# A change to a kernel

A Trainium2 kernel in Tile for eight cores. Each change is traced through the code before it is run; then its result is given, and at the end why.

## The inputs

From the reference program:

~~~python
kernel_name = 'mk_sandwich_d1_jaxref_r4_b7be8c'
~~~

The reference program's inputs, by name, type and shape, before any split over the cores:

~~~text
L0_attn_x: bfloat16 [2, 4096, 256]
L0_attn_W_in: bfloat16 [1024, 256]
L0_attn_W_x: bfloat16 [34, 512]
L0_attn_W_dt: bfloat16 [512, 1]
L0_attn_b_dt: bfloat16 [512]
L0_attn_A_log: bfloat16 [512, 16]
L0_attn_B_bias: bfloat16 [16]
L0_attn_C_bias: bfloat16 [16]
L0_attn_B_norm_w: bfloat16 [16]
L0_attn_C_norm_w: bfloat16 [16]
L0_attn_rope_freqs: bfloat16 [8]
L0_attn_D: bfloat16 [512]
L0_attn_W_out: bfloat16 [256, 512]
L0_ffn_ln1_g: bfloat16 [256]
L0_ffn_ln1_b: bfloat16 [256]
L0_ffn_w1: bfloat16 [1024, 256]
L0_ffn_b1: bfloat16 [1024]
L0_ffn_ln2_g: bfloat16 [1024]
L0_ffn_ln2_b: bfloat16 [1024]
L0_ffn_w2: bfloat16 [256, 1024]
L0_ffn_b2: bfloat16 [256]
~~~

## The kernel

This version passes the check below. Parts that the changes do not touch are left out, as marked.

~~~python
import contextlib
import numpy as np
import concourse.bass as bass
from concourse import mybir
A = mybir.AluOpType
F = mybir.ActivationFunctionType
bf = mybir.dt.bfloat16
f32 = mybir.dt.float32
i32 = mybir.dt.int32
X = mybir.AxisListType.X
ENG = mybir.EngineType
NT = 9
NC = 1088
NP = 1090
SBS = [(0, 6), (6, 9)]
E1B = 7
HEAT = (3, 5)
HALO = [48, 24, 24, 24] + [12] * 12
DECAY = 16.7
PIECES = [(64, 576), (576, 1088), (0, 64)]
def col(t):
    return 0 if t == 0 else 64 + 128 * (t - 1)
def input_shard_spec():
    return {}
def kernel(tc, ins, outs):
    nc = tc.nc
    V, S, G, T = nc.vector, nc.scalar, nc.gpsimd, nc.tensor
    out = outs[0][:, :, :].flatten_outer_dims()
    x = ins["L0_attn_x"][:, :, :].flatten_outer_dims()
    tab = np.zeros((8, 128, 10), np.float32)
    for r in range(8):
        tab[r, :, 0] = 1.0 if r % 4 == 0 else 0.0
        tab[r, :, 1] = 1.0 - tab[r, :, 0]
        for q in range(8):
            tab[r, :, 2 + q] = 1.0 if q // 4 == r // 4 and q < r else 0.0
    ftab = nc.inline_tensor(tab, name="ftab")
    pid = nc.sync.partition_id()
    es = contextlib.ExitStack()
    P = es.enter_context(tc.sbuf_pool(name="P", bufs=1))
    DR = es.enter_context(tc.tile_pool(name="DR", bufs=1, space=bass.MemoryType.DRAM))
    QF = es.enter_context(tc.sbuf_pool(name="QF", bufs=1))
    fs = contextlib.ExitStack()
    FP = fs.enter_context(tc.sbuf_pool(name="FP", bufs=1))
    F2 = fs.enter_context(tc.sbuf_pool(name="F2", bufs=3))
    PF = fs.enter_context(tc.psum_pool(name="PF", bufs=7))
    PW = fs.enter_context(tc.psum_pool(name="PW", bufs=1))
    def mm():
        return PF.tile([128, 512], f32, name="mm", tag="mm")
    def mmb():
        return PF.tile([128, 1024], bf, name="mmb", tag="mm")
    xt = P.tile([128, NT, 256], bf, name="xt")
# ... lines 52 to 56 left out
    fl = P.tile([128, 10], f32, name="fl")
    nc.sync.dma_start(out=fl[:], in_=ftab[bass.ds(pid, 1), :, :].rearrange("o p f -> (o p) f"))
    def vec(name, n, pool=P, eng=nc.sync):
        t = pool.tile([128, n], bf, name="v_" + name)
        eng.dma_start(out=t[:], in_=ins[name][:].rearrange("(c p) -> p c", p=128))
        return t
    def bc(name, o, eng=nc.sync):
        a = ins[name][:]
        eng.dma_start(out=o, in_=a.unsqueeze(0).to_broadcast([128, a.shape[0]]))
    Alog = FP.tile([128, 4, 16], bf, name="Alog")
    nc.scalar.dma_start(out=Alog[:], in_=ins["L0_attn_A_log"][:, :].rearrange("(c p) s -> p c s", p=128))
    WinT = FP.tile([128, 2, 1024], bf, name="WinT")
    nc.scalar.dma_start_transpose(WinT[:], ins["L0_attn_W_in"][:, :])
    w1T = FP.tile([128, 2, 1024], bf, name="w1T")
    w2T = FP.tile([128, 8, 256], bf, name="w2T")
    WoT = P.tile([128, 4, 256], bf, name="WoT")
# ... lines 73 to 75 left out
    wxn = FP.tile([34, 512], bf, name="wxn")
    nc.gpsimd.dma_start(out=wxn[:], in_=ins["L0_attn_W_x"][:, :])
    wdt = FP.tile([128, 4], bf, name="wdt")
# ... lines 79 to 85 left out
    bias32 = FP.tile([128, 32], bf, name="bias32")
    nw32 = FP.tile([128, 32], bf, name="nw32")
    bc("L0_attn_B_bias", bias32[:, 0:16])
    bc("L0_attn_C_bias", bias32[:, 16:32])
    bc("L0_attn_B_norm_w", nw32[:, 0:16])
    bc("L0_attn_C_norm_w", nw32[:, 16:32])
    frq = FP.tile([128, 8], bf, name="frq")
    bc("L0_attn_rope_freqs", frq[:])
    Dd = vec("L0_attn_D", 4, FP)
    b2b = FP.tile([128, 256], bf, name="b2b")
    bc("L0_ffn_b2", b2b[:])
    ident = P.tile([128, 128], bf, name="ident")
    onesb = P.tile([128, 128], bf, name="onesb")
    V.memset(onesb[:], 1.0)
    G.affine_select(out=ident[:], in_=onesb[:], pattern=[[1, 128]], compare_op=A.is_equal, fill=0.0, base=0, channel_multiplier=-1)
    mhalf = P.tile([128, 32], f32, name="mhalf")
    V.memset(mhalf[:], -0.5)
    phalf = P.tile([128, 32], f32, name="phalf")
    V.memset(phalf[:], 0.5)
    onesf = P.tile([128, 128], f32, name="onesf")
    V.memset(onesf[:], 1.0)
    o512f = FP.tile([128, 128], f32, name="o512f")
    V.memset(o512f[:], 1.0 / 512)
    tri = FP.tile([128, 128], f32, name="tri")
    G.affine_select(out=tri[:], in_=onesf[:], pattern=[[1, 128]], compare_op=A.is_ge, fill=0.0, base=0, channel_multiplier=-1)
    ntop = FP.tile([128, 128], f32, name="ntop")
    V.memset(ntop[:], 0.0)
    V.memset(ntop[0:64, :], -1.0)
    o512 = FP.tile([128, 1], bf, name="o512")
    V.memset(o512[:], 1.0 / 512)
    xz = FP.tile([128, 256], bf, name="xz")
    V.memset(xz[:], 0.0)
    o1024 = P.tile([128, 128], bf, name="o1024")
    V.memset(o1024[:], 1.0 / 1024)
    xp = P.tile([128, 4, NP], bf, name="xp")
    sz = P.tile([128, 4, NP], bf, name="sz")
    dt16 = P.tile([128, 4, NP], bf, name="dt16")
    at = ax = QF.tile([128, 4, NP], bf, name="at", tag="qa")
    rr = QF.tile([128, 4, NP], bf, name="rr", tag="qb")
    rx = QF.tile([128, 4, NP], bf, name="rx", tag="qc")
    G.memset(dt16[:, :, NC:NP], 0.0)
    G.memset(rr[:, :, NC:NP], 0.0)
    mx = FP.tile([128, NT + 1], f32, name="mx")
    V.memset(mx[:, 0:1], 0.0)
    hl = P.tile([128, 64], f32, name="hl")
    V.memset(hl[:], 0.0)
    WxT = FP.tile([128, 4, 34], bf, name="WxT")
    WxB = FP.tile([128, 4, 2, 128], bf, name="WxB")
    wdtf = FP.tile([128, 4], f32, name="wdtf")
    bdtf = FP.tile([128, 4], f32, name="bdtf")
    def rpow(o, i, n, scale, eps, half, pool):
        t = pool.tile([128, 32], f32, name="rpt")
        V.tensor_scalar(t[:, 0:n], i, scale, eps, A.mult, A.add)
        G.tensor_tensor(o, t[:, 0:n], half[:, 0:n], A.pow)
# ... lines 140 to 143 left out
    warm = PW.tile([128, 512], f32, name="warm", tag="mw")
    for _ in range(22):
        T.matmul(warm[:, 0:256], o1024[:], xz[:], start=True, stop=True)
    Ac = P.tile([128, 64], f32, name="Ac")
    S.activation(Ac[:], Alog[:].rearrange("p c s -> p (c s)"), F.Exp)
    epst = FP.tile([128, 1], f32, name="epst")
    V.memset(epst[:], 1e-5)
    S.preload_act_table(F.Sqrt)
    st = FP.tile([128, NT, 6], f32, name="st")
    mv = FP.tile([128, NT, 2], f32, name="mv")
    sd = FP.tile([128, NT], f32, name="sd")
    rs = FP.tile([128, NT], f32, name="rs")
    xnT = FP.tile([128, 2, NP], bf, name="xnT")
    V.memset(mv[:, 0, :], 1.0)
    def ln_stats(g_):
        for j in g_:
            q = 64 if j == 0 else 128
            V.bn_stats(st[0:q, j, :], xt[0:q, j, :])
            if j != g_[0]:
                i = g_[g_.index(j) - 1]
                q = 64 if i == 0 else 128
                V.bn_aggr(mv[0:q, i, :], st[0:q, i, :])
        q = 64 if g_[-1] == 0 else 128
        V.bn_aggr(mv[0:q, g_[-1], :], st[0:q, g_[-1], :])
    def ln_apply(js):
        p = mmb()
        o = 0
        for j in js:
            q = 64 if j == 0 else 128
            xn = F2.tile([128, 256], bf, name="xn")
            V.tensor_scalar(xn[0:q, :], xt[0:q, j, :], mv[0:q, j, 0:1], rs[0:q, j:j + 1], A.subtract, A.mult)
            for k in range(2):
                T.transpose(p[:, k * 512 + o:k * 512 + o + q], xn[0:q, k * 128:(k + 1) * 128], ident[0:q, 0:q])
            o += q
        pv = p[:].rearrange("p (k c) -> p k c", k=2)[:, :, 0:o]
        S.activation(xnT[:, :, col(js[0]):col(js[0]) + o], pv, F.Identity)
    def proj(e0, a, b):
# ... lines 181 to 188 left out
        for e in range(4):
            p = mm()
            for k in range(2):
                T.matmul(p[:, 0:n], WinT[:, k, (e0 + e) * 128:(e0 + e + 1) * 128], xnT[:, k, a:b], start=k == 0, stop=k == 1)
            r.append(p)
        return r
    def proj1(e, a, b):
        p = mm()
        for k in range(2):
            T.matmul(p[:, 0:b - a], WinT[:, k, e * 128:(e + 1) * 128], xnT[:, k, a:b], start=k == 0, stop=k == 1)
        return p
    def psilu(ps_, dst, a, b, es_=range(4)):
        if b - a == 64:
            S.activation(dst[:, :, a:b], ps_[0][:, 0:256].rearrange("p (e n) -> p e n", e=4), F.Silu)
            return
        for e in es_:
            S.activation(dst[:, e, a:b], ps_[e][:, 0:b - a], F.Silu)
    def heat(n):
        w = mm()
        for _ in range(n):
            T.matmul(w[:, 0:256], o1024[:], xz[:], start=True, stop=True)
    absw = FP.tile([128, 4], f32, name="absw")
    def abs_sum(w, o):
        for i in range(2):
            V.tensor_reduce(absw[:, o + i:o + i + 1], w[:, i * 1024:(i + 1) * 1024], axis=X, op=A.add, apply_absolute_value=True)
# ... lines 214 to 230 left out
    V.reciprocal(rs[:, 0:1], sd[:, 0:1])
    V.tensor_scalar(rs[0:64, 0:1], rs[0:64, 0:1], fl[0:64, 1:2], None, A.mult)
    psilu(px0, xp, *PIECES[0], es_=(0, 1))
    ln_apply((5, 6, 7, 8))
# ... lines 235 to 243 left out
    W1g = P.tile([128, 2, 1024], bf, name="W1g")
    W2c = P.tile([128, 8, 257], bf, name="W2c")
    b1p = P.tile([128, 8], f32, name="b1p")
    cbc = P.tile([128, 256], f32, name="cbc")
    m1s = P.tile([128, 2], f32, name="m1s")
    t1 = FP.tile([128, 2, 1024], bf, name="t1")
    t2 = P.tile([128, 8, 256], bf, name="t2")
    w2x = FP.tile([128, 8, 256], bf, name="w2x")
    thr = FP.tile([128, 4], f32, name="thr")
    diagD = P.tile([128, 4, 128], bf, name="diagD")
    def pw():
        return PW.tile([128, 512], f32, name="mw", tag="mw")
    def flat(t):
        return t[:].rearrange("p a b -> p (a b)")
    def tern(src, tmp, tn, idx, eng=V):
        eng.tensor_scalar(tmp, src, thr[:, 2 + idx:3 + idx], None, A.is_lt)
        eng.tensor_scalar(tn, src, thr[:, idx:idx + 1], None, A.is_gt)
        eng.tensor_tensor(tn, tn, tmp, A.subtract)
    be2b = FP.tile([128, 8, 128], bf, name="be2b")
    g2f = P.tile([128, 8], f32, name="g2f")
    Ddf = P.tile([128, 4], f32, name="Ddf")
    g1f = FP.tile([128, 2], f32, name="g1f")
    G.tensor_copy(be2b[:], be2[:].unsqueeze(2).to_broadcast([128, 8, 128]))
    psilu(proj(0, *PIECES[2]), xp, *PIECES[2])
    th = FP.tile([128, NC], f32, name="th")
    lam = P.tile([128, NC], bf, name="lam")
    acc = FP.tile([128, 8], f32, name="acc")
    frqf = FP.tile([128, 8], f32, name="frqf")
    RT = P.tile([128, NT, 34], bf, name="RT")
    bn = FP.tile([128, NT, 32], f32, name="bn")
    sq = FP.tile([128, NT, 32], f32, name="sq")
    ms = FP.tile([128, 2 * NT], f32, name="ms")
    r2 = FP.tile([128, 2 * NT], f32, name="r2")
    lb = lam[:].unsqueeze(1)
    def products(a, b, la, lz, eng):
        eng.tensor_tensor(at[:, :, a:b], dt16[:, :, a:b], lb[:, :, a:b].to_broadcast([128, 4, b - a]), A.mult)
        eng.tensor_tensor(rr[:, :, a:b], dt16[:, :, a:b], at[:, :, a:b], A.subtract)
    def products2(a, b, la, lz, eng):
        eng.tensor_tensor(rx[:, :, la:lz], rr[:, :, la + 1:lz + 1], xp[:, :, la:lz], A.mult)
        eng.tensor_tensor(ax[:, :, a:b], at[:, :, a:b], xp[:, :, a:b], A.mult)
    def gates(k, a, b):
        pl = mm()
        for c in range(4):
            T.matmul(pl[:, 0:b - a], WxB[:, c, 1, :], xp[:, c, a:b], start=c == 0, stop=c == 3)
        S.activation(th[:, a:b], pl[:, 0:b - a], F.Tanh, scale=0.5)
        pd = mm()
        for c in range(4):
            T.matmul(pd[:, 0:b - a], WxB[:, c, 0, :], xp[:, c, a:b], start=c == 0, stop=c == 3)
        return pd
# ... lines 293 to 295 left out
    p = pw()
    T.matmul(p[:, 0:4], onesf[:], absw[:], start=True, stop=True)
    V.tensor_reduce(m1s[:], p[:, 0:4].rearrange("p (a b) -> p a b", b=2), axis=X, op=A.add)
    V.tensor_scalar(m1s[:], m1s[:], 1.0 / 262144, 1e-5, A.mult, A.max)
    V.tensor_scalar(thr[:, 0:2], m1s[:], 0.5, None, A.mult)
    V.tensor_scalar(thr[:, 2:4], m1s[:], -0.5, None, A.mult)
    V.tensor_scalar(g2f[:], g2[:], m1s[:, 1:2], None, A.mult)
    V.memset(W2c[:, :, 256:257], 1.0)
    rm1 = FP.tile([128, 1], f32, name="rm1")
# ... lines 305 to 307 left out
    V.tensor_tensor(lam[:, 64:65], lam[:, 64:65], fl[:, 0:1], A.max)
    pds.append(gates(1, *PIECES[1]))
    pds.append(gates(2, *PIECES[2]))
    for i, (a, b) in enumerate(PIECES):
        for c in range(4):
            S.activation(dt16[:, c, a:b], pds[i][:, 0:b - a], F.Softplus, scale=wdtf[:, c:c + 1], bias=bdtf[:, c:c + 1], **({"accum_out": acc[:, i * 4 + c:i * 4 + c + 1]} if i < 2 else {}))
    S.activation(frqf[:], frq[:], F.Softplus)
    ps = mm()
# ... lines 316 to 327 left out
    tern(w1T[:, 1, :], W1g[:, 1, :], t1[:, 1, :], 0)
    products(64, 576, 64, 575, V)
    products2(64, 576, 64, 575, V)
    heat(38)
    accr = FP.tile([128, 1], f32, name="accr")
    V.tensor_reduce(accr[:], acc[:], axis=X, op=A.add)
    ptot = PW.tile([128, 512], f32, name="mw", tag="mw")
    T.matmul(ptot[:, 0:1], o512f[:], accr[:], start=True, stop=True)
    pm = mm()[:, 0:NT]
    for j in list(range(1, NT)) + [0]:
        for c in range(4):
            T.matmul(pm[:, j:j + 1], dt16[:, c, col(j):col(j) + 128], o512[:], start=c == 0, stop=c == 3)
    win = FP.tile([128, 3, 4], f32, name="win")
    wa = FP.tile([128, 4, 16], f32, name="wa")
    worst = FP.tile([128, 1], f32, name="worst")
    isbad = FP.tile([128, 1], f32, name="isbad")
    badi = P.tile([1, 1], i32, name="badi")
    Av = Ac[:].rearrange("p (c s) -> p c s", s=16)
    for i, (h, s0, s1) in enumerate(((48, 0, 1), (24, 1, 4), (12, 4, 16))):
        V.tensor_reduce(win[:, i, :], dt16[:, :, 64 - h:64], axis=X, op=A.add)
        V.tensor_tensor(wa[:, :, s0:s1], Av[:, :, s0:s1], win[:, i, :].unsqueeze(2).to_broadcast([128, 4, s1 - s0]), A.mult)
    V.tensor_reduce(worst[:], wa[:].rearrange("p c s -> p (c s)"), axis=X, op=A.max)
    V.tensor_scalar(isbad[:], worst[:], -DECAY, fl[:, 1:2], A.is_gt, A.mult)
    tot = P.tile([128, 1], f32, name="tot")
    V.tensor_copy(tot[:], ptot[:, 0:1])
    tots = P.tile([128, 8, 1], f32, name="tots")
    with tc.collective(replica_groups=[list(range(8))], shared_outs=[tots[:]], sems=1) as cc:
        (recv,) = cc.sems
        inc = cc.remote_dma_broadcast_einops(tots[:], tot[:], remote_sem=recv, repeat="R p f -> S p R f")
        cc.wait_inc(recv, inc, acquire=[tots[:]])
    pz1 = [proj1(4, *PIECES[1])]
    pbad = mm()
    T.matmul(pbad[0:1, 0:1], onesf[:, 0:1], isbad[:], start=True, stop=True)
    V.tensor_copy(badi[:], pbad[0:1, 0:1])
    md = FP.tile([128, NT], f32, name="md")
    V.tensor_scalar(frqf[:], frqf[:], float(1 / (2 * np.pi)), None, A.mult)
    V.tensor_copy(md[:], pm)
    V.tensor_tensor_scan(mx[:, 1:NT], onesf[:, 0:NT - 1], md[:, 1:NT], 0.0, A.mult, A.add)
    pz1.append(proj1(5, *PIECES[1]))
    pc = PW.tile([128, 512], f32, name="mw", tag="mw")
    T.matmul(pc[:, 0:NT], tri[:], md[:], start=True, stop=False)
    T.matmul(pc[:, 1:NT], onesf[:], mx[:, 0:NT - 1], start=False, stop=False)
    T.matmul(pc[:, 0:1], ntop[:], md[:, 0:1], start=False, stop=True)
    pz1 += [proj1(6, *PIECES[1]), proj1(7, *PIECES[1])]
    products(576, 705, 575, 704, G)
    products2(576, 705, 575, 704, G)
    psilu(pz, sz, *PIECES[0])
    psilu(pz1, sz, *PIECES[1])
    products(0, 64, 0, 64, V)
    products2(0, 64, 0, 64, V)
    MG = float(1.5 * 2 ** 23)
    dg = P.tile([128, NT, 17, 128], bf, name="dg")
    def exact_state():
        FB = ff.enter_context(tc.sbuf_pool(name="FB", bufs=1))
        G_ = FB.tile([128, 64], f32, name="fG")
        cum0 = FB.tile([128, 1], f32, name="fcum")
        first = FB.tile([128, 1], f32, name="ffirst")
        V.memset(G_[:], 0.0)
        V.memset(cum0[:], 0.0)
        V.memset(first[:], 1.0)
        me = nc.partition_id()
        with tc.For_i(0, (me % 4) * 16, 1) as i:
            B1 = 65
            xb = FB.tile([128, 256], bf, name="fx")
            nc.sync.dma_start(out=xb[0:B1, :], in_=x[bass.ds(nc.s_assert_within((me - me % 4) * 1024 + i * 64, 0, 7104), B1), :])
            fst = FB.tile([128, 6], f32, name="fst")
            fmv = FB.tile([128, 2], f32, name="fmv")
            fr = FB.tile([128, 1], f32, name="fr")
# ... lines 396 to 399 left out
            fxn = FB.tile([128, 256], bf, name="fxn")
# ... lines 401 to 404 left out
            fxT = FB.tile([128, 2, 128], bf, name="fxT")
# ... lines 406 to 410 left out
            fxp = FB.tile([128, 4, 128], bf, name="fxp")
# ... lines 412 to 416 left out
            fla = FB.tile([128, 128], f32, name="fla")
# ... lines 418 to 421 left out
            fdt = FB.tile([128, 4, 128], bf, name="fdt")
            for c in range(4):
                S.activation(fdt[:, c, 0:B1], p[:, 0:B1], F.Softplus, scale=wdtf[:, c:c + 1], bias=bdtf[:, c:c + 1])
            fat = FB.tile([128, 4, 128], bf, name="fat")
            frr = FB.tile([128, 4, 128], bf, name="frr")
# ... lines 427 to 429 left out
            frx = FB.tile([128, 4, 64], bf, name="frx")
# ... lines 431 to 435 left out
            fwT = FB.tile([64, 512], bf, name="fwT")
# ... lines 437 to 442 left out
            fmd = FB.tile([64, 1], f32, name="fmd")
            V.tensor_copy(fmd[:], p[0:64, 16:17])
            fb = FB.tile([64, 16], f32, name="fb")
            V.tensor_tensor(fb[:], p[0:64, 0:16], bias32[0:64, 0:16], A.add)
            p = mm()
            T.matmul(p[0:64, 0:1], tri[0:64, 0:64], fmd[:], start=True, stop=True)
            T.matmul(p[:, 1:2], onesf[0:64, :], fmd[:], start=True, stop=True)
            fcu = FB.tile([64, 1], f32, name="fcu")
            V.tensor_tensor(fcu[:], p[0:64, 0:1], cum0[0:64, :], A.add)
            V.tensor_tensor(cum0[:], cum0[:], p[:, 1:2], A.add)
            fsq = FB.tile([64, 16], f32, name="fsq")
            fms = FB.tile([64, 1], f32, name="fms")
# ... lines 455 to 459 left out
            fan = FB.tile([64, 2, 8], f32, name="fan")
            fkk = FB.tile([64, 2, 8], f32, name="fkk")
            fsc = FB.tile([64, 2, 8], f32, name="fsc")
            V.tensor_scalar(fan[:, 0], frqf[0:64, :], fcu[:], None, A.mult)
            V.tensor_scalar(fan[:, 1], fan[:, 0], 0.25, None, A.add)
            V.tensor_scalar(fkk[:], fan[:], MG, MG, A.add, A.subtract)
            V.tensor_tensor(fan[:], fan[:], fkk[:], A.subtract)
            S.activation(fsc[:], fan[:], F.Sin, scale=float(2 * np.pi * (1 - 2e-7)))
            fq = [FB.tile([64, 8], f32, name=f"fq{t}") for t in range(4)]
# ... lines 469 to 473 left out
            fR = FB.tile([64, 16], bf, name="fR")
# ... lines 475 to 477 left out
            fdg = FB.tile([64, 16, 64], bf, name="fdg")
            G.affine_select(out=fdg[:], in_=fR[:].unsqueeze(2).to_broadcast([64, 16, 64]), pattern=[[0, 16], [1, 64]], compare_op=A.is_equal, fill=0.0, base=0, channel_multiplier=-1)
            for c in range(4):
                fg = FB.tile([128, 16, 64], bf, name="fg")
                for h in range(2):
                    p = mm()
                    for s in range(8):
                        k = c * 16 + h * 8 + s
                        T.matmul(p[:, s * 64:(s + 1) * 64], fwT[:, c * 128:(c + 1) * 128], fdg[:, h * 8 + s, :], start=True, stop=True)
                        fE = FB.tile([128, 64], f32, name="fE")
                        S.activation(fE[:], fdt[:, c, 0:64], F.Exp, scale=Ac[:, k:k + 1])
                        V.tensor_tensor_scan(fg[:, h * 8 + s, :], fE[:], p[:, s * 64:(s + 1) * 64], G_[:, k:k + 1], A.mult, A.add)
                V.tensor_copy(G_[:, c * 16:(c + 1) * 16], fg[:, :, 63])
                V.tensor_copy(hl[:, c * 16:c * 16 + 1], fg[:, 0:1, 63 - 48])
                V.tensor_copy(hl[:, c * 16 + 1:c * 16 + 4], fg[:, 1:4, 63 - 24])
                V.tensor_copy(hl[:, c * 16 + 4:c * 16 + 16], fg[:, 4:16, 63 - 12])
    bad = nc.values_load(badi[0:1, 0:1], min_val=0, max_val=128)
    with tc.If(bad != 0):
        with contextlib.ExitStack() as ff:
            exact_state()
    G.tensor_scalar(W1g[:, 0, :], t1[:, 0, :], g1f[:, 0:1], None, A.mult)
    pmk = FP.tile([128, 8], f32, name="pmk")
    V.tensor_tensor(pmk[:], fl[:, 2:10], tots[:].rearrange("p r o -> p (r o)"), A.mult)
    off = FP.tile([128, 1], f32, name="off")
    V.tensor_reduce(off[:], pmk[:], axis=X, op=A.add)
    ang = FP.tile([128, 2, NT, 8], f32, name="ang")
    kk = FP.tile([128, 2, NT, 8], f32, name="kk")
    V.scalar_tensor_tensor(ang[:, 0], pc[:, 0:NT].unsqueeze(2).to_broadcast([128, NT, 8]), off[:], frqf[:].unsqueeze(1).to_broadcast([128, NT, 8]), A.add, A.mult)
    V.tensor_scalar(ang[:, 1], ang[:, 0], 0.25, None, A.add)
    V.tensor_scalar(kk[:], ang[:], MG, MG, A.add, A.subtract)
    V.tensor_tensor(ang[:], ang[:], kk[:], A.subtract)
    wT = P.tile([128, NT, 512], bf, name="wT")
    rT = P.tile([128, NT, 512], bf, name="rT")
    def wt(j, p):
        q = 64 if j == 0 else 128
        js = slice(col(j), col(j) + q)
        for c in range(4):
            T.matmul(p[0:q, c * 128:(c + 1) * 128], ax[:, c, js], ident[:], start=True, stop=False)
            T.matmul(p[0:q, c * 128:(c + 1) * 128], rx[:, c, js], ident[:], start=False, stop=True)
        S.activation(wT[0:q, j, :], p[0:q, :], F.Identity)
    def rt(js, p):
        for i, j in enumerate(js):
            for c in range(4):
                T.transpose(p[:, i * 512 + c * 128:i * 512 + (c + 1) * 128], rx[:, c, col(j):col(j) + 128], ident[:])
        S.activation(rT[:, js[0]:js[0] + len(js), :].rearrange("p j d -> p (j d)"), p[:, 0:len(js) * 512], F.Identity)
    sc = FP.tile([128, 2, NT, 8], f32, name="sc")
    S.preload_act_table(F.Sin)
    S.activation(sc[:], ang[:], F.Sin, scale=float(2 * np.pi * (1 - 2e-7)))
    S.preload_act_table(F.Exp)
    for j in (1, 2, 3, 4, 5, 0):
        wt(j, mm())
    bv = bn[:].rearrange("p j (b s) -> p (j b) s", b=2)
    V.tensor_tensor(bv, bv, r2[:].unsqueeze(2).to_broadcast([128, 2 * NT, 16]), A.mult)
    cb = FP.tile([128, NT, 16], f32, name="cb")
    tern(flat(w2T)[:, 1024:2048], flat(w2x)[:, 1024:2048], flat(t2)[:, 1024:2048], 1)
    V.tensor_scalar(W1g[:, 1, :], t1[:, 1, :], g1f[:, 1:2], None, A.mult)
    V.scalar_tensor_tensor(cb[:], bn[:, :, 0:16], -1.0, bn[:, :, 16:32], A.mult, A.mult)
    m1 = FP.tile([128, NT, 2, 8], f32, name="m1")
    m2 = FP.tile([128, NT, 2, 8], f32, name="m2")
    m3 = FP.tile([128, NT, 2, 8], f32, name="m3")
    m4 = FP.tile([128, NT, 2, 8], f32, name="m4")
    bq = bn[:].rearrange("p j (b s t) -> p j b s t", b=2, t=2)
    ev, od = bq[:, :, :, :, 0], bq[:, :, :, :, 1]
    cs = sc[:, 1].unsqueeze(2).to_broadcast([128, NT, 2, 8])
    sn = sc[:, 0].unsqueeze(2).to_broadcast([128, NT, 2, 8])
    rB = RT[:, :, 0:16].rearrange("p j (s t) -> p j s t", t=2)
    rC = RT[:, :, 17:33].rearrange("p j (s t) -> p j s t", t=2)
    V.tensor_tensor(m1[:], ev, cs, A.mult)
    V.tensor_tensor(m2[:], od, sn, A.mult)
    V.tensor_tensor(m3[:], ev, sn, A.mult)
    V.tensor_tensor(m4[:], od, cs, A.mult)
    V.tensor_tensor(rB[:, :, :, 0], m1[:, :, 0], m2[:, :, 0], A.subtract)
    V.tensor_tensor(rB[:, :, :, 1], m3[:, :, 0], m4[:, :, 0], A.add)
    V.tensor_tensor(rC[:, :, :, 0], m1[:, :, 1], m2[:, :, 1], A.subtract)
    V.tensor_tensor(rC[:, :, :, 1], m3[:, :, 1], m4[:, :, 1], A.add)
    def diag(j, s0, s1):
        G.affine_select(out=dg[:, j, s0:s1, :], in_=RT[:, j, s0:s1].unsqueeze(2).to_broadcast([128, s1 - s0, 128]), pattern=[[0, s1 - s0], [1, 128]], compare_op=A.is_equal, fill=0.0, base=0, channel_multiplier=-1)
    for s0 in (0, 2):
        for j in (0, 1, 2):
            V.tensor_tensor(dg[:, j, s0:s0 + 2, :], ident[:].unsqueeze(1).to_broadcast([128, 2, 128]), RT[:, j, s0:s0 + 2].unsqueeze(2).to_broadcast([128, 2, 128]), A.mult)
        for j in (3, 4, 5):
            diag(j, s0, s0 + 2)
    cbr = FP.tile([128, NT], f32, name="cbr")
    V.tensor_reduce(cbr[:], cb[:], axis=X, op=A.add)
    V.tensor_copy(RT[:, :, 16], cbr[:])
    cb1 = mm()
    for m in range(8):
        for k in range(2):
            T.matmul(cb1[:, m:m + 1], t1[:, k, m * 128:(m + 1) * 128], be1[:, k:k + 1], start=k == 0, stop=k == 1)
    for m in range(8):
        T.matmul(cb1[:, 256:512], be2b[:, m, :], t2[:, m, :], start=m == 0, stop=m == 7)
    cdr = DR.tile([16, 1024], bf, name="cdr")
    ct = FP.tile([16, 1024], bf, name="ct")
    p = mmb()
    for j in range(8):
        T.transpose(p[0:16, j * 128:(j + 1) * 128], RT[:, j + 1, 17:33], ident[:])
    V.tensor_copy(ct[:], p[0:16, :])
    nc.sync.dma_start(out=cdr[:, :], in_=ct[:])
    V.scalar_tensor_tensor(b1p[:], b1[:], rm1[:], cb1[:, 0:8], A.mult, A.add)
    V.scalar_tensor_tensor(cbc[:], cb1[:, 256:512], m1s[:, 1:2], b2b[:], A.mult, A.add)
    for s0, s1 in ((4, 8), (8, 12), (12, 17)):
        for j in range(SBS[0][1]):
            diag(j, s0, s1)
    md_.__exit__(None, None, None)
    fs.close()
    Q = es.enter_context(tc.sbuf_pool(name="Q", bufs=1, reuse_waits="tile"))
    R2 = es.enter_context(tc.sbuf_pool(name="R2", bufs=2, reuse_waits="tile"))
    R3 = es.enter_context(tc.sbuf_pool(name="R3", bufs=3, reuse_waits="tile"))
    PY = es.enter_context(tc.psum_pool(name="PY", bufs=1, reuse_waits="tile"))
    PS = es.enter_context(tc.psum_pool(name="PS", bufs=2, reuse_waits="tile"))
    vs = contextlib.ExitStack()
    RE = [vs.enter_context(tc.sbuf_pool(name="RE", bufs=4, reuse_waits="tile")), None]
    PV = [vs.enter_context(tc.psum_pool(name="PV", bufs=2, reuse_waits="tile")), None]
    W0 = col(SBS[0][1])
    def banks(a, b):
        r = []
        while a < b:
            e = min(b, (a // 512 + 1) * 512)
            r.append((a, e))
            a = e
        return r
    YG = [None, None]
    pend = []
    class Block:
        def __init__(self, bi):
            self.bi = bi
            t0, t1 = SBS[bi]
            self.t0, self.t1 = t0, t1
            self.c0, self.c1 = col(t0), col(t1)
            self.n = self.c1 - self.c0
            self.m0 = 64 if bi == 0 else 0
            self.nm = self.n - self.m0
            self.ta = max(t0, 1)
            self.Cb = {}
            self.ys = [None] * 4
            self.gs = {}
            self.es = {}
            self.made = 0
            self.madev = 0
            self.vs = {}
            self.hold = False
        def load_c(self, s0):
            c = self.Cb[s0] = R2.tile([128, 4, W0 - 64], bf, name="Cb", bufs=5)
            a = self.c0 + self.m0 - 64
            nc.sync.dma_start(out=c[:, :, 0:self.nm], in_=cdr[s0:s0 + 4, a:a + self.nm].unsqueeze(0).to_broadcast([128, 4, self.nm]))
        def accumulate(self, i):
            c, s0 = i // 4, (i % 4) * 4
            nm, m0, c0 = self.nm, self.m0, self.c0
            g = self.gs[i]
            def part(*ss):
                y = self.ys[c]
                for s in ss:
                    for a, b in banks(0, nm):
                        T.matmul(y[:, a:b], ident[:], g[:, s, m0 + a:m0 + b], start=False, stop=s0 + s == 15)
            def first():
                y = self.ys[c] = PY.tile([128, 1024], f32, name="y")
                for a, b in banks(0, nm):
                    T.matmul(y[:, a:b], diagD[:, c, :], xp[:, c, c0 + m0 + a:c0 + m0 + b], start=True, stop=False)
            def second():
                y = self.ys[c]
                for j in range(self.ta, self.t1):
                    a = col(j) - c0 - m0
                    T.matmul(y[:, a:a + 128], rT[:, j, c * 128:(c + 1) * 128], dg[:, j, 16, :], start=False, stop=False)
            def done():
                self.gs.pop(i)
                V.tensor_tensor(YG[self.bi][:, c, 0:nm], self.ys[c][:, 0:nm], sz[:, c, c0 + m0:self.c1], A.mult)
            if s0 == 0:
                return [[first], [second, lambda: part(0)], [lambda: part(1)], [lambda: part(2, 3)]]
            if s0 == 12:
                return [[lambda: part(0)], [lambda: part(1)], [lambda: part(2)], [lambda: part(3), lambda: pend.append(done)]]
            return [[lambda k=k: part(k)] for k in range(4)]
        def decay(self, k):
            bi, n = self.bi, self.n
            for t in range(self.made, self.made if self.hold else min(k + 1 + (1 if bi == 0 else E1B - 2), 64)):
                b0 = 64 - HALO[t % 16] if bi == 0 else 0
                if bi == 0:
                    E = RE[0].tile([128, W0], f32, name="E")
                else:
                    E = RE[1].tile([128, n], f32, name="E1")
                S.activation(E[:, b0:n], dt16[:, t // 16, self.c0 + b0:self.c1], F.Exp, scale=Ac[:, t:t + 1])
                self.es[t] = E
                self.made = t + 1
            return self.es.pop(k)
        def values(self, k):
            bi, c0, c, s = self.bi, self.c0, k // 16, k % 16
            cs_ = slice(c * 128, (c + 1) * 128)
            vo = 64 if bi == 0 else 0
            v = self.vs[k] = PV[bi].tile([128, 1024 if bi == 0 else 512], f32, name="v")
            self.madev = k + 1
            if bi == 0:
                b0 = 64 - HALO[s]
                T.matmul(v[:, vo + b0:vo + 64], wT[0:64, 0, cs_], dg[0:64, 0, s, b0:64], start=True, stop=True)
            for j in range(self.ta, self.t1):
                a = col(j) - c0 + vo
                T.matmul(v[:, a:a + 128], wT[:, j, cs_], dg[:, j, s, :], start=True, stop=True)
            h0 = 768 if bi == 0 else 384
            for _ in range(HEAT[bi]):
                T.matmul(v[:, h0:h0 + 128], ident[:], ident[:], start=True, stop=True)
        def group(self, i, mid, slot):
            bi, n, m0, c0 = self.bi, self.n, self.m0, self.c0
            c, s0 = i // 4, (i % 4) * 4
            cs_ = slice(c * 128, (c + 1) * 128)
            vo = 64 if bi == 0 else 0
            if c == 0:
                self.load_c(s0)
            g = self.gs[i] = R3.tile([128, 4, W0], bf, name="g")
            for s in range(s0, s0 + 4):
                k = c * 16 + s
                b0 = 64 - HALO[s] if bi == 0 else 0
                for t in range(self.madev, min(k + 1 + (0 if bi == 0 else 2), 64)):
                    self.values(t)
                v = self.vs.pop(k)
                E = self.decay(k)
                V.tensor_tensor_scan(g[:, s - s0, b0:n], E[:, b0:n], v[:, vo + b0:vo + n], hl[:, k:k + 1], A.mult, A.add)
                mid(s - s0)
                slot()
            if bi == 0:
                V.tensor_copy(hl[:, c * 16 + s0:c * 16 + s0 + 4], g[:, :, n - 1])
            eng = V if bi == 1 and i >= 14 else G
            eng.tensor_tensor(g[:, :, m0:n], g[:, :, m0:n], self.Cb[s0][:, :, 0:self.nm], A.mult)
    def tail(bi):
        yg = YG[bi]
        t0, t1 = SBS[bi]
        t0 = max(t0, 1)
        nt = t1 - t0
        npad = nt * 128
        N0 = SBS[0][1] - 1
        def small(name, *shape):
            return R2.tile([128] + list(shape), f32, name=name)
        def mm():
            return PS.tile([128, 512], f32, name="mm", tag="mm")
        xu = QF.tile([128, 2, N0, 256], f32, name="xu", tag="qb")
        x1, u = xu[:, 0], xu[:, 1]
        xm = QF.tile([128, 2, N0 * 256], bf, name="xm", tag="qc")
# ... lines 712 to 719 left out
        xns = R2.tile([128, N0, 256], bf, name="xns", bufs=1)
        pairs = [(j0, min(j0 + 2, nt)) for j0 in range(0, nt, 2)]
        pp = {}
        def s1(j0, j1):
            p = pp[j0] = mm()
            for j in range(j0, j1):
                o = (j - j0) * 256
                for c in range(4 if bi == 0 else 3):
                    T.matmul(p[:, o:o + 256], yg[:, c, j * 128:(j + 1) * 128], WoT[:, c, :], start=c == 0 and (bi == 0 or j == j0), stop=c == 3)
        def s1b(j0, j1):
            for j in range(j0, j1):
                o = (j - j0) * 256
                T.matmul(pp[j0][:, o:o + 256], yg[:, 3, j * 128:(j + 1) * 128], WoT[:, 3, :], start=False, stop=j == j1 - 1)
        def s2(j0, j1):
            p = pp[j0]
            for j in range(j0, j1):
                o = (j - j0) * 256
                V.bn_stats(st[:, j, :], p[:, o:o + 256])
            for j in range(j0, j1):
                V.bn_aggr(mv[:, j, :], st[:, j, :])
            rpow(rs[:, j0:j1], mv[:, j0:j1, 1], j1 - j0, 1.0, 1e-5, mhalf, R2)
        def s3(j0, j1):
            p = pp.pop(j0)
            for j in range(j0, j1):
                o = (j - j0) * 256
                V.scalar_tensor_tensor(x1[:, j, :], p[:, o:o + 256], rs[:, j:j + 1], xt[:, t0 + j, :], A.mult, A.add)
            for j in range(j0, j1):
                V.bn_stats(st2[:, j, :], x1[:, j, :])
            for j in range(j0, j1):
                V.bn_aggr(mv2[:, j, :], st2[:, j, :])
            rpow(rsb[:, j0:j1], mv2[:, j0:j1, 1], j1 - j0, 1.0 + 1e-5, 1e-10, mhalf, R2)
            V.tensor_tensor(sm[:, 8, j0:j1], mv[:, j0:j1, 0], rs[:, j0:j1], A.mult)
        def s4(j0, j1):
            V.scalar_tensor_tensor(nb[:, j0:j1], mv2[:, j0:j1, 0], -1.0, rsb[:, j0:j1], A.mult, A.mult)
        def s5(j0, j1):
            for j in range(j0, j1):
                S.activation(xns[:, j, :], x1[:, j, :], F.Identity, scale=rsb[:, j:j + 1], bias=nb[:, j:j + 1])
        def s6(j0, j1):
            p = PS.tile([128, 1024], bf, name="mmb", tag="mm")
            n = (j1 - j0) * 128
            for j in range(j0, j1):
                for k in range(2):
                    T.transpose(p[:, k * 256 + (j - j0) * 128:k * 256 + (j - j0 + 1) * 128], xns[:, j, k * 128:(k + 1) * 128], ident[:])
            S.activation(x2T[:, :, j0 * 128:j1 * 128], p[:, 0:512].rearrange("p (k c) -> p k c", k=2)[:, :, 0:n], F.Identity)
        sm = R2.tile([128, 10, N0], f32, name="sm")
        def s7(j0, j1):
            for j in range(j0, j1):
                G.tensor_scalar(x1[:, j, :], x1[:, j, :], sm[:, 8, j:j + 1], None, A.subtract)
        stages = [s1, s2, s3, s4, s5, s6, s7]
        order = list(enumerate(stages))
        if bi == 0:
            order = list(zip((0, 1, 3, 5, 6, 8, 9), stages))[::-1]
        if bi == 1:
            for pr in pairs:
                s1(*pr)
            yield
            stages[0] = s1b
            order = list(enumerate(stages))
        for t in range(len(pairs) + (9 if bi == 0 else len(stages) - 1)):
            for d, f in order:
                if 0 <= t - d < len(pairs):
                    f(*pairs[t - d])
            if bi and len(pairs) - 1 <= t < len(pairs) + 3:
                w = PV[1].tile([128, 512], f32, name="v")
                for _ in range(12 if t == len(pairs) - 1 else 3):
                    T.matmul(w[:], ident[:], wT[:, 1, :], start=True, stop=True)
            yield
        a = QF.tile([128, 8, N0 * 128], bf, name="a", tag="qa")
        jk = R2.tile([128, 128], bf, name="jk")
# ... lines 789 to 804 left out
        def f1_all():
            for m in range(8):
                p = mm()
                for k in range(2):
                    T.matmul(p[:, 0:npad], W1g[:, k, m * 128:(m + 1) * 128], x2T[:, k, 0:npad], start=k == 0, stop=k == 1)
                S.activation(a[:, m, 0:npad], p[:, 0:npad], F.Gelu, scale=m1s[:, 0:1], bias=b1m[:, m:m + 1])
        def f2(j):
            p = pf[j] = mm() if bi == 0 else PV[1].tile([128, 512], f32, name="v")
            js = slice(j * 128, (j + 1) * 128)
            for m in range(8):
                T.matmul(p[:, 0:257], a[:, m, js], W2c[:, m, :], start=m == 0, stop=m == 7)
            for m in range(8):
                T.matmul(p[:, 384:512], a[:, m, js], a[:, m, js], start=m == 0, stop=m == 7)
        def f3(j):
            p = pf[j]
            V.tensor_scalar(sm[:, 0, j:j + 1], p[:, 256:257], 1.0 / 1024, None, A.mult)
            V.scalar_tensor_tensor(jk[:], p[:, 384:512], 1.0 / 1024, ident[:], A.mult, A.mult, accum_out=sm[:, 1, j:j + 1])
            V.tensor_tensor(sm[:, 2, j:j + 1], sm[:, 0, j:j + 1], sm[:, 0, j:j + 1], A.mult)
            V.tensor_tensor(sm[:, 3, j:j + 1], sm[:, 1, j:j + 1], sm[:, 2, j:j + 1], A.subtract)
            V.tensor_scalar(sm[:, 3, j:j + 1], sm[:, 3, j:j + 1], 0.0, 1e-5, A.max, A.add)
            G.tensor_tensor(sm[:, 4, j:j + 1], sm[:, 3, j:j + 1], phalf[:, 0:1], A.pow)
        def f4(j):
            p = pf.pop(j)
            V.scalar_tensor_tensor(u[:, j, :], cbc[:], sm[:, 4, j:j + 1], p[:, 0:256], A.mult, A.add)
            V.bn_stats(st3[:, j, :], u[:, j, :])
            V.bn_aggr(mv3[:, j, :], st3[:, j, :])
            V.scalar_tensor_tensor(sm[:, 5, j:j + 1], sm[:, 3, j:j + 1], 1e-5, mv3[:, j, 1:2], A.mult, A.add)
            G.tensor_tensor(sm[:, 6, j:j + 1], sm[:, 5, j:j + 1], mhalf[:, 0:1], A.pow)
        def f5(j):
            V.scalar_tensor_tensor(mine[:, j, :], u[:, j, :], sm[:, 6, j:j + 1], x1[:, j, :], A.mult, A.add)
        if bi == 0:
            ready = []
            for j0, j1 in pairs:
# ... lines 838 to 841 left out
                for j in ready:
                    f5(j)
                ready = list(range(j0, j1))
                yield
                yield
# ... lines 847 to 868 left out
            every = DR.tile([8, nt, 128, 256], bf, name="every")
            dst = every[:].rearrange("r j p d -> p r j d")
            with tc.collective(replica_groups=[list(range(8))], shared_outs=[every[:]], sems=1) as cc:
                (recv,) = cc.sems
                cc.remote_dma_broadcast_einops(dst, mine[:, 0:nt, :], remote_sem=recv, repeat="R p j d -> S p R j d")
# ... lines 874 to 877 left out
            yield
        else:
            ov = out.rearrange("(r j p) d -> p r j d", r=8, p=128)[:, :, t0 - 1:t1 - 1, :]
            dst = dg[:, 0:3].rearrange("p j s c -> p (j s c)")[:, 0:2048 * nt].rearrange("p (j r d) -> p j r d", r=8, j=nt)
            with tc.collective(replica_groups=[list(range(8))], shared_outs=[dst], sems=nt) as cc:
                def f6(j):
                    f5(j)
                    cc.remote_dma_broadcast_einops(dst[:, j], mine[:, j, :], remote_sem=cc.sems[j], repeat="R p d -> S p R d")
                f1_all()
                steps = [f2, f3, f4, f6]
                for t in range(nt + len(steps) - 1):
                    for d, f in reversed(list(enumerate(steps))):
                        if 0 <= t - d < nt:
                            f(t - d)
# ... lines 892 to 895 left out
    def l_diag():
        for c in range(4):
            S.activation(diagD[:, c, :], ident[:], F.Identity, scale=Ddf[:, c:c + 1])
    rm = P.tile([128, 10], f32, name="rm")
    def l_w2():
        for m in range(8):
            S.activation(t2[:, m, :], t2[:, m, :], F.Identity, scale=g2f[:, m:m + 1], accum_out=rm[:, m:m + 1])
        G.tensor_scalar(rm[:, 0:8], rm[:, 0:8], -1.0 / 256, None, A.mult)
    nmw = P.tile([128, 256], bf, name="nmw")
    def l_mean():
        p = PS.tile([128, 512], f32, name="mm", tag="mm")
        for m in range(8):
            T.matmul(p[:, 0:256], o1024[:], t2[:, m, :], start=m == 0, stop=m == 7)
        S.activation(nmw[:], p[:, 0:256], F.Identity, scale=-1.0, accum_out=rm[:, 8:9])
        G.tensor_scalar(rm[:, 8:9], rm[:, 8:9], -1.0 / 256, None, A.mult)
        G.tensor_tensor(rm[:, 0:8], rm[:, 0:8], rm[:, 8:9].to_broadcast([128, 8]), A.add)
        S.activation(cbc[:], cbc[:], F.Identity, accum_out=rm[:, 9:10])
        G.tensor_scalar(rm[:, 9:10], rm[:, 9:10], 1.0 / 256, None, A.mult)
        G.tensor_scalar(cbc[:], cbc[:], rm[:, 9:10], None, A.subtract)
    def l_w2c(m):
        p = PS.tile([128, 512], f32, name="mm", tag="mm")
        for i in range(2):
            T.matmul(p[:, i * 256:(i + 1) * 256], ident[:], t2[:, m + i, :], start=True, stop=False)
            T.matmul(p[:, i * 256:(i + 1) * 256], ident[:], nmw[:], start=False, stop=True)
        for i in range(2):
            S.activation(W2c[:, m + i, 0:256], p[:, i * 256:(i + 1) * 256], F.Identity, bias=rm[:, m + i:m + i + 1])
    def mmq(dt_=f32):
        return PS.tile([128, 512 if dt_ is f32 else 1024], dt_, name="mmq", tag="mm")
    late = {q: [] for q in range(16)}
    late[0] = [l_diag, lambda: rt((1, 2), mmq(bf))]
    late[1] = [lambda: rt((3, 4), mmq(bf)), lambda: rt((5,), mmq(bf))]
    b1h = P.tile([128, 16], bf, name="b1h")
    b1q = P.tile([16, 128], bf, name="b1q")
    sel = P.tile([16, 8], bf, name="sel")
    b1m = P.tile([128, 8], f32, name="b1m")
    def l_b1():
        G.tensor_scalar(b1m[:], b1p[:], m1s[:, 0:1], None, A.mult)
        G.tensor_copy(b1h[:, 0:8], b1p[:])
        G.tensor_tensor(b1h[:, 8:16], b1p[:], b1h[:, 0:8], A.subtract)
        G.tensor_tensor(sel[:], ident[0:16, 0:8], ident[0:16, 8:16], A.add)
    def l_b1q():
        p = mmq(bf)
        T.transpose(p[0:16, 0:128], b1h[:], ident[:])
        S.activation(b1q[:], p[0:16, 0:128], F.Identity)
    late[2].append(l_b1)
    late[9].append(l_b1q)
    late[3].append(l_w2)
    late[4].append(l_mean)
    for m in range(0, 8, 2):
        late[5 + m // 2].append(lambda m=m: l_w2c(m))
    prod = []
    def late_mul(out, x0, x1):
        return lambda: G.tensor_tensor(out, x0, x1, A.mult)
    e0, e1 = col(SBS[1][0]), NC
    for h in range(2):
        hs = slice(2 * h, 2 * h + 2)
        prod.append(late_mul(at[:, hs, e0 + 1:e1], dt16[:, hs, e0 + 1:e1], lb[:, :, e0 + 1:e1].to_broadcast([128, 2, e1 - e0 - 1])))
        prod.append(lambda hs=hs: G.tensor_tensor(rr[:, hs, e0 + 1:e1], dt16[:, hs, e0 + 1:e1], at[:, hs, e0 + 1:e1], A.subtract))
        prod.append(late_mul(rx[:, hs, e0:e1], rr[:, hs, e0 + 1:e1 + 1], xp[:, hs, e0:e1]))
        prod.append(late_mul(ax[:, hs, e0 + 1:e1], at[:, hs, e0 + 1:e1], xp[:, hs, e0 + 1:e1]))
    for q, f in enumerate(prod):
        late[2 + q].append(f)
    for i, j in enumerate(range(*SBS[1])):
        late[12 + i].append(lambda j=j: wt(j, mmq()))
    RTf = P.tile([128, 3, 17], f32, name="RTf")
    late[0].append(lambda: G.tensor_copy(RTf[:], RT[:, SBS[1][0]:, 0:17]))
    def adiag(i):
        j, s_ = i // 17, i % 17
        S.activation(dg[:, SBS[1][0] + j, s_, :], ident[:], F.Identity, scale=RTf[:, j, s_:s_ + 1])
    ad = list(range(51))
    late[14].append(lambda: rt((6, 7), mmq(bf)))
    late[15].append(lambda: rt((8,), mmq(bf)))
    blocks = [Block(0), Block(1)]
    YG[0] = Q.tile([128, 4, col(SBS[0][1]) - 64], bf, name="yg0")
    YG[1] = Q.tile([128, 4, NC - col(SBS[1][0])], bf, name="yg1")
    with contextlib.nullcontext():
        side = [iter(())]
        def slot():
            next(side[0], None)
        todo = []
        for q in range(32):
            blk, i = blocks[q // 16], q % 16
            if q == 16:
                vs.close()
                RE[1] = es.enter_context(tc.sbuf_pool(name="RE1", bufs=E1B, reuse_waits="tile"))
                PV[1] = es.enter_context(tc.psum_pool(name="PV1", bufs=4, reuse_waits="tile"))
            if q >= 2:
                todo += blocks[(q - 2) // 16].accumulate((q - 2) % 16)
            def mid(k):
                while pend:
                    pend.pop(0)()
                if ad and q >= 2:
                    adiag(ad.pop(0))
                for _ in range(2 if q >= 18 and k == 0 else 1):
                    if todo:
                        for f in todo.pop(0):
                            f()
                if q == 18 and k == 0:
                    side[0] = tail(0)
            blk.group(i, mid, slot)
            for f in late.get(q, ()):
                f()
        for _ in side[0]:
            pass
        todo += blocks[1].accumulate(14)
        todo[-1].append(lambda: last.append(tail(1)))
        todo[-1].append(lambda: next(last[0]))
        last = []
        todo += blocks[1].accumulate(15)
# ... lines 1005 to 1011 left out
        for _ in last[0]:
            pass
    ms_.__exit__(None, None, None)
    es.close()
~~~

## The check

Each version is built for the chip and then run in the instruction-level simulator with its race detector on. The run must end, and the outputs must be finite and agree with the reference within bounds. A version can fail by a data race, a semaphore race, a deadlock, NaN or inf, wrong values, a read of memory that it has not written, or a refusal by the build. The simulator fills memory that was never written with NaN and refuses most reads of bytes that still belong to an earlier tile. Tile gives a tile its slot at its first write; tiles of one tag take their slots in the order in which the code first writes them, while other ready work may be reordered; a deadlock over slots is found when the kernel is built. The race detector takes semaphore waits and drains, with what follows from them, as order. Queue order serves between TensorE's matmuls and transposes, except in the row-tile case below; on another engine it does not order a compute instruction's write after an earlier compute instruction's read, whatever the distance. It also counts as data races, when nothing orders them, two engines on one PSUM bank and 32-partition quadrant, reads included; two matmuls from different row tiles of one tiling mode into one bank and quadrant; and two Pool instructions in which different Q7 cores both read or both write the same 16 partitions, the cores being counted from each operand's start partition. A wait on an engine's compute instruction covers its earlier compute instructions. Most reads of SBUF or PSUM bytes last written under another tensor's name are refused, padding included.

## Change 1, to the kernel above

~~~diff
--- before.py
+++ after.py
@@ -12,7 +12,7 @@
 NT = 9
 NC = 1088
 NP = 1090
-SBS = [(0, 6), (6, 9)]
+SBS = [(0, 7), (7, 9)]
 E1B = 7
 HEAT = (3, 5)
 HALO = [48, 24, 24, 24] + [12] * 12
@@ -102,7 +102,7 @@
     V.memset(mhalf[:], -0.5)
     phalf = P.tile([128, 32], f32, name="phalf")
     V.memset(phalf[:], 0.5)
-    onesf = P.tile([128, 128], f32, name="onesf")
+    onesf = FP.tile([128, 128], f32, name="onesf")
     V.memset(onesf[:], 1.0)
     o512f = FP.tile([128, 128], f32, name="o512f")
     V.memset(o512f[:], 1.0 / 512)
@@ -369,8 +369,8 @@
     T.matmul(pc[:, 1:NT], onesf[:], mx[:, 0:NT - 1], start=False, stop=False)
     T.matmul(pc[:, 0:1], ntop[:], md[:, 0:1], start=False, stop=True)
     pz1 += [proj1(6, *PIECES[1]), proj1(7, *PIECES[1])]
-    products(576, 705, 575, 704, G)
-    products2(576, 705, 575, 704, G)
+    products(704, 833, 703, 832, G)
+    products2(704, 833, 704, 832, G)
     psilu(pz, sz, *PIECES[0])
     psilu(pz1, sz, *PIECES[1])
     products(0, 64, 0, 64, V)
@@ -506,6 +506,8 @@
     V.tensor_scalar(ang[:, 1], ang[:, 0], 0.25, None, A.add)
     V.tensor_scalar(kk[:], ang[:], MG, MG, A.add, A.subtract)
     V.tensor_tensor(ang[:], ang[:], kk[:], A.subtract)
+    products(576, 704, 575, 703, V)
+    products2(576, 704, 575, 704, V)
     wT = P.tile([128, NT, 512], bf, name="wT")
     rT = P.tile([128, NT, 512], bf, name="rT")
     def wt(j, p):
@@ -524,7 +526,7 @@
     S.preload_act_table(F.Sin)
     S.activation(sc[:], ang[:], F.Sin, scale=float(2 * np.pi * (1 - 2e-7)))
     S.preload_act_table(F.Exp)
-    for j in (1, 2, 3, 4, 5, 0):
+    for j in (1, 2, 3, 4, 5, 6, 0):
         wt(j, mm())
     bv = bn[:].rearrange("p j (b s) -> p (j b) s", b=2)
     V.tensor_tensor(bv, bv, r2[:].unsqueeze(2).to_broadcast([128, 2 * NT, 16]), A.mult)
@@ -555,7 +557,7 @@
     for s0 in (0, 2):
         for j in (0, 1, 2):
             V.tensor_tensor(dg[:, j, s0:s0 + 2, :], ident[:].unsqueeze(1).to_broadcast([128, 2, 128]), RT[:, j, s0:s0 + 2].unsqueeze(2).to_broadcast([128, 2, 128]), A.mult)
-        for j in (3, 4, 5):
+        for j in (3, 4, 5, 6):
             diag(j, s0, s0 + 2)
     cbr = FP.tile([128, NT], f32, name="cbr")
     V.tensor_reduce(cbr[:], cb[:], axis=X, op=A.add)
@@ -586,7 +588,7 @@
     PY = es.enter_context(tc.psum_pool(name="PY", bufs=1, reuse_waits="tile"))
     PS = es.enter_context(tc.psum_pool(name="PS", bufs=2, reuse_waits="tile"))
     vs = contextlib.ExitStack()
-    RE = [vs.enter_context(tc.sbuf_pool(name="RE", bufs=4, reuse_waits="tile")), None]
+    RE = [vs.enter_context(tc.sbuf_pool(name="RE", bufs=3, reuse_waits="tile")), None]
     PV = [vs.enter_context(tc.psum_pool(name="PV", bufs=2, reuse_waits="tile")), None]
     W0 = col(SBS[0][1])
     def banks(a, b):
@@ -617,7 +619,7 @@
             self.vs = {}
             self.hold = False
         def load_c(self, s0):
-            c = self.Cb[s0] = R2.tile([128, 4, W0 - 64], bf, name="Cb", bufs=5)
+            c = self.Cb[s0] = R2.tile([128, 4, W0 - 64], bf, name="Cb", bufs=4)
             a = self.c0 + self.m0 - 64
             nc.sync.dma_start(out=c[:, :, 0:self.nm], in_=cdr[s0:s0 + 4, a:a + self.nm].unsqueeze(0).to_broadcast([128, 4, self.nm]))
         def accumulate(self, i):
@@ -670,7 +672,7 @@
             for j in range(self.ta, self.t1):
                 a = col(j) - c0 + vo
                 T.matmul(v[:, a:a + 128], wT[:, j, cs_], dg[:, j, s, :], start=True, stop=True)
-            h0 = 768 if bi == 0 else 384
+            h0 = 896 if bi == 0 else 384
             for _ in range(HEAT[bi]):
                 T.matmul(v[:, h0:h0 + 128], ident[:], ident[:], start=True, stop=True)
         def group(self, i, mid, slot):
@@ -923,7 +925,7 @@
         return PS.tile([128, 512 if dt_ is f32 else 1024], dt_, name="mmq", tag="mm")
     late = {q: [] for q in range(16)}
     late[0] = [l_diag, lambda: rt((1, 2), mmq(bf))]
-    late[1] = [lambda: rt((3, 4), mmq(bf)), lambda: rt((5,), mmq(bf))]
+    late[1] = [lambda: rt((3, 4), mmq(bf)), lambda: rt((5, 6), mmq(bf))]
     b1h = P.tile([128, 16], bf, name="b1h")
     b1q = P.tile([16, 128], bf, name="b1q")
     sel = P.tile([16, 8], bf, name="sel")
@@ -957,14 +959,13 @@
         late[2 + q].append(f)
     for i, j in enumerate(range(*SBS[1])):
         late[12 + i].append(lambda j=j: wt(j, mmq()))
-    RTf = P.tile([128, 3, 17], f32, name="RTf")
+    RTf = P.tile([128, 2, 17], f32, name="RTf")
     late[0].append(lambda: G.tensor_copy(RTf[:], RT[:, SBS[1][0]:, 0:17]))
     def adiag(i):
         j, s_ = i // 17, i % 17
         S.activation(dg[:, SBS[1][0] + j, s_, :], ident[:], F.Identity, scale=RTf[:, j, s_:s_ + 1])
-    ad = list(range(51))
-    late[14].append(lambda: rt((6, 7), mmq(bf)))
-    late[15].append(lambda: rt((8,), mmq(bf)))
+    ad = list(range(34))
+    late[14].append(lambda: rt((7, 8), mmq(bf)))
     blocks = [Block(0), Block(1)]
     YG[0] = Q.tile([128, 4, col(SBS[0][1]) - 64], bf, name="yg0")
     YG[1] = Q.tile([128, 4, NC - col(SBS[1][0])], bf, name="yg1")
~~~

### Trace

1. The diff, in order.
   - `SBS` becomes (0,7),(7,9). `W0`, `N0`, both blocks, both tails and every `col(SBS...)` follow.
   - `onesf` moves from pool `P` to `FP`.
   - The Pool products move to columns 704–833. New Vector products cover 576–704 and touch `at`, `rr`, `rx`, `ax`.
   - `wt` adds j=6. `diag` adds j=6 for s0 = 0, 2.
   - `RE` goes from 4 to 3 buffers, `Cb` from 5 to 4.
   - `h0` goes from 768 to 896 in the PSUM tile `v`.
   - The `rt` groups become (5,6) and (7,8). `RTf` has 2 rows and `ad` has 34 entries.

2. Column starts: `col(5)=576`, `col(6)=704`, `col(7)=832`, `col(8)=960`, end 1088. So block 0 has n=832, nm=768, and block 1 has n=nm=256.

3. Is every column of `at`, `rr`, `rx`, `ax` written before it is read?
   - `at`/`rr`/`ax`: 64–576 (V), 704–833 (G), 0–64 (V), 576–704 (V), and late 833–1088. No gap.
   - `rx`: `products2(64, 576, 64, 575, V)` gives 64–575, then 704–832 on G, 0–64, and `products2(576, 704, 575, 704, V)` gives 575–704. The late part starts at e0=832.
   - Shifted reads: G's rx[704:832] reads rr[705:833], written by G just before. V's rx[575:704] reads rr[576:705]; element 704 came from G earlier in the code, so Tile places a cross-engine wait. Late rx[832:1088] reads rr[833:1089], and 1088 is zero from `G.memset(rr[:, :, NC:NP], 0.0)`.
   - In `products`, `la` and `lz` are unused, so the 703 there is inert. Coverage closes.

4. Do the alias `at = ax` and the Pool instructions race? `ax` is rewritten in place only after `rr` read `at`. Each range does `products` before `products2`, and the late list keeps at, rr, rx, ax order per half. All Pool operands here start at partition 0 with 128 partitions, so the Q7 cores see the same partitions each time. The range 0–64 reads rr[64], written by V with 64–576. Nothing is left unordered.

5. `wT`, `rT` and `dg` per tile. The `wt` loop now writes j=0..6; late[12] and late[13] write 7 and 8, after the late products at late[2]..late[9]. `rt` writes (1,2), (3,4), (5,6), then (7,8) at q=14; each is 2×512 = 1024 bf16, one bank. Block 0's `second` for c=0 enters `todo` at q=2, after late[1]. Block 1's first accumulation is at q=18.
   `dg` for j=6: s=0..3 from the edited loop, 4..16 from `for j in range(SBS[0][1])`. For j=7, 8: `ad` has 2×17 = 34 entries, one per `mid` from q=2, four per group, so the last falls at q=10. Block 1 reads them from q=16 (its values lookahead starts there). `RTf` copies `RT[:, 7:, 0:17]`, 2 rows, matching its shape; index i=33 gives j=1, s=16.

6. PSUM in block 0. `y` spans 768 columns: `banks(0,768)` gives (0,512),(512,768), within its two banks. `v` is 1024 fp32. The tile for j=6 starts at 704+64 = 768 and ends at 896; halo columns end at 128. Heat occupies 896–1024, no overlap, and the scan reads only up to 64+832 = 896. The heat matmul with start=True clears bits, not data, over its bank, as the Trainium skill's PSUM page states; no accumulation is open in `v`, so values stand. Banks: PY 2, PS 2, PV 4, total 8. In block 1 the two tiles use 0–256 and heat 384–512.

7. Can 3 `E` slots or 4 `Cb` slots deadlock? In block 0 `decay(k)` makes tiles through k+1, so two are live at most. `Cb` is loaded only for c=0: four in block 0 at q=0..3, all live to q=12..15. At q=16 the load for s0=0 reuses the slot last read by group 12's multiply; q=17, 18, 19 wait on groups 13, 14, 15. All those readers are earlier in code and need nothing from block 1. It closes. Widths: 768 columns from cdr offset 0, then 256 from 768, ending at 1024.

8. Does any use of `onesf` follow `fs.close()`? Printed uses are `tri`, `absw`, `pbad`, the scan, `pc` and `exact_state`, all before. Later printed code uses `ident`, `mhalf`, `phalf`, `o1024`. Some tail lines are left out and cannot be read.

9. SBUF in the late phase is tight, so in bytes, rounding rows to 32:
   - printed `P` tiles without `onesf`: 110,560 (`dg` 39,168, `wT`+`rT` 18,432, xp/sz/dt16 26,208, the rest smaller).
   - `QF`: `a` 12,288 and `xu` 12,288 now set qa and qb, plus qc 8,736 = 33,312.
   - `Q`: 6,144+2,048 = 8,192. `R3`: 3×6,656 = 19,968. `RE`: 3×3,328 = 9,984.
   - `R2`: `Cb` 4×6,144 = 24,576, `xns` 3,072, `jk` 512, `sm` 512, `rpt` 256, and small statistics of roughly 1.5 KiB whose declarations are left out.
   The sum is about 212,480 against about 212,800. It fits by some hundred bytes, with left-out tiles uncertain. Block 1 swaps `RE` for 7×1,024, which is less. In the first phase the printed `FP` and `F2` come to about 50 KB over 143,872, and `FB` roughly 14 KB, so near 208,000: also under.

10. The tails. Tail 0 has nt=6 and pairs (0,2),(2,4),(4,6): still three pairs, so the use of the two PS slots has the same length. Third `s1` waits for `s3` of pair 0 one slot later; between them V runs one scan, whose values were issued up to two ahead (`min(k + 1 + 2, 64)`), so PE is not needed by it. `mine` and `x2T` slices come from left-out lines. The per-tile loop there previously served two-tile pairs, and the last is now one too.
    Tail 1 has nt=2, one pair (0,2). `s1` opens only j=0 with start=True; tile j=1 then finds clear bits and overwrites, and `s1b` adds. `f1_all` uses npad=256. `dst` needs 2048×2 = 4096 of 6528 elements of `dg[:, 0:3]`, block 0's tiles, no longer read. `ov` selects 6:8, and `every` has six rows. Two semaphores serve j=0, 1.

11. Slot reuse in `QF`: tail 0's `xu`, `xm`, `a` replace rr, rx, at. Their last reads are late[9], late[14] and late[13], while tail 0 starts at q=18. Tile orders the reuse.

12. Weighing: the riskiest new access is V's read of rr[704], closed by the earlier G product and Tile's tracking. The largest doubt is the narrow space sum together with left-out tail lines; freeing `onesf`, a `Cb` and an `E` buffer offsets the larger tiles. No printed line leads to a failure, so a pass is forecast.

Verdict before the run: it passes the check (chance of passing: 80 in 100).

### Result

The version passed the check.

## Why change 1 passed

A near version read memory that it had not written, or went out of bounds:

~~~text
concourse.bass_interp.WorkerFailure: Worker process crashed during simulation: 1 (exit code 1), 2 (exit code 1), 3 (exit code 1), 4 (exit code 1), 5 (exit code 1), 6 (exit code 1), 7 (exit code 1), 8 (exit code 1)
Worker 1 raised RuntimeError: Attempt to read data for sbuf tensor rx_188 (id: 42) accessed memory that's partially uninitialized
(The other workers' errors are in this exception's `raised`, and on stderr.)
~~~

From that version to this one:

~~~diff
--- before.py
+++ after.py
@@ -507,4 +507,6 @@
     V.tensor_scalar(kk[:], ang[:], MG, MG, A.add, A.subtract)
     V.tensor_tensor(ang[:], ang[:], kk[:], A.subtract)
+    products(576, 704, 575, 703, V)
+    products2(576, 704, 575, 704, V)
     wT = P.tile([128, NT, 512], bf, name="wT")
     rT = P.tile([128, NT, 512], bf, name="rT")
@@ -527,6 +529,4 @@
     for j in (1, 2, 3, 4, 5, 6, 0):
         wt(j, mm())
-    products(576, 704, 575, 703, V)
-    products2(576, 704, 575, 704, V)
     bv = bn[:].rearrange("p j (b s) -> p (j b) s", b=2)
     V.tensor_tensor(bv, bv, r2[:].unsqueeze(2).to_broadcast([128, 2 * NT, 16]), A.mult)
~~~

The easiest break is the order of the new Vector products against the `wt` loop. `products2(64, 576, 64, 575, V)` stops `rx` at column 574, and the Pool call now writes only 704 to 831. Columns 575 to 703 come only from `products2(576, 704, 575, 704, V)`. `wt(4)` covers columns 448 to 575 and multiplies `rx[:, c, js]`, so it needs column 575; `wt(5)` needs 576 to 703. In the passing version both product calls stand before `for j in (1, 2, 3, 4, 5, 6, 0):`, so every column is written before it is read. They also follow the Pool products, so the read of `rr[704]` is fed.

The near version has the same two calls after the loop. Its message names a read of `rx` as "partially uninitialized". The instruction is not named, but it is likely the `wt(4)` read of `rx`: only its last column, 575, is missing, while `wt(5)` would first read `ax` on 576 to 703, which lies in `at` and was unwritten too. The deciding rule: a matmul's read of unwritten memory fails the check, and Tile orders a read only behind writes that the code places earlier. Moving the calls is the whole difference between the runs. A chip run of either version is not run.

The trace in hindsight. The forecast was right. Step 3 decided it by listing which call writes each column, but it compared the new Vector calls with their own shifted reads and never with the `wt` loop that reads `rx` 575 to 703; step 5 lists that loop without its place. Step 12 ranks `rr[704]` highest, whereas the near version failed on `rx`. One step is false. Step 11 says of rr, rx and at "Their last reads are late[9], late[14] and late[13]"; `rr` is last read by the seventh entry of `prod`, which lands in late[8], and late[9] reads `at` and `xp`. The result settles the space doubt of step 9 and the doubts of steps 8 and 10, which rested partly on left-out tail lines.

To carry over. When a change moves the producer of some columns to a new place, find the first reader of each column, the boundary column 575 of a shifted range included, and check that the producer stands before it in the code.
